# A change to a kernel

A Trainium2 kernel in raw Bass. Each change is traced through the code before it is run; then its result is given, and at the end why.

## The inputs

The reference program's inputs, by name, type and shape:

~~~text
x: float32 [64, 64, 128]
ctx_1024: float32 [64, 64, 128]
L0_attn_Wq: float32 [128, 64]
L0_attn_Wk: float32 [128, 16]
L0_attn_Wv: float32 [128, 32]
L0_attn_Wp: float32 [128, 128]
L0_attn_bp: float32 [128]
L0_xattn_igate_kernel: float32 [384, 8]
L0_xattn_igate_bias: float32 [8]
L0_xattn_fgate_kernel: float32 [384, 8]
L0_xattn_fgate_bias: float32 [8]
L0_xattn_outnorm_weight: float32 [8, 16]
L0_ffn_ternary_weight: int32 [128, 128]
L0_ffn_bias: float32 [128]
L0_ffn_act_scale: float32 []
L1_attn_Wqkv_w: float32 [384, 128]
L1_attn_Wqkv_b: float32 [384]
L1_attn_out_w: float32 [128, 128]
L1_attn_out_b: float32 [128]
L1_xattn_w_q: float32 [128, 128]
L1_xattn_b_q: float32 [128]
L1_xattn_w_k: float32 [128, 128]
L1_xattn_b_k: float32 [128]
L1_xattn_w_v: float32 [128, 128]
L1_xattn_b_v: float32 [128]
L1_xattn_w_o: float32 [128, 128]
L1_xattn_b_o: float32 [128]
L1_ffn_Wg: float32 [8, 128]
L1_ffn_W1: float32 [8, 341, 128]
L1_ffn_W2: float32 [8, 341, 128]
L1_ffn_W3: float32 [8, 128, 341]
~~~

## The kernel

This version passes the check below. Parts that the changes do not touch are left out, as marked.

~~~python
from contextlib import ExitStack
import concourse.bass as bass
from concourse import mybir
ALU = mybir.AluOpType
ACT = mybir.ActivationFunctionType
AX = mybir.AxisListType
F32 = mybir.dt.float32
BF16 = mybir.dt.bfloat16
U32 = mybir.dt.uint32
P = 128
SEQ = 64
TPC = 4
CW = TPC * P
NCH = 8
# ... lines 15 to 44 left out
def over_chunks(eng, chain, lens, prologue, body, epilogue=None):
    first, each = lens
    if chain:
        chain.at(0)
    prologue()
    body(0, 0, True)
    if chain:
        assert chain.n == first, (chain.n, first)
    with eng.Fori(0, (NCH - 2) // 2) as it:
        for u in range(2):
            if chain:
                chain.at(it * (2 * each) + (u * each + first))
            body(it * 2 + (1 + u), (1 + u) % 2, True)
            if chain:
                assert chain.n == each, (chain.n, each)
    if chain:
        chain.at((NCH - 2) * each + first)
    body(NCH - 1, (NCH - 1) % 2, False)
    if epilogue:
        epilogue()
def behind(c, u, i, lag, steps, what):
# ... lines 66 to 68 left out
    elif not is_first(c):
# ... lines 70 to 74 left out
def is_first(c):
    return isinstance(c, int) and c == 0
# ... lines 77 to 79 left out
class Attn:
# ... lines 81 to 100 left out
    def base(self, c):
        n = len(self.phases)
        if is_first(c):
            return n
        return (c - 1) * len(self.orders["mid"]) + (n + len(self.orders["first"]))
    def use(self, c, key):
        kind = "first" if is_first(c) else "last" if isinstance(c, int) and c == NCH - 1 else "mid"
        return self.base(c) + self.orders[kind].index(key)
    def prep(self, c, phase):
        if is_first(c):
# ... lines 111 to 114 left out
def decoder(nc, x_in, ctx_in, c32, c16, attn_w, ml_w, ffn_w, ffn_t, ffn_s, moe_g, moe_w1, moe_w2, moe_w3, out):
# ... lines 116 to 118 left out
    with ExitStack() as stack:
# ... lines 120 to 127 left out
        ffw = sb("ffw", [P, P + 1])
# ... lines 129 to 137 left out
        xT = sb("xT", [P, 2, CW])
# ... lines 139 to 146 left out
        tmp = sb("tmp", [P, 2, CW])
# ... lines 148 to 206 left out
        S = {}
        for st in stages:
            S[st.name] = {k: sem(f"{st.name}_{k}") for k in (
                "x_in0", "x_in1", "staged", "x_norm", "x_kept", "mix_full", "mix_free", "k_spread0", "k_spread1", "score", "shifted", "prob",
                "recip", "scaled", "turned", "turned_out", "ctx_full", "ctx_done", "stat", "rstd", "dve")}
        M = {k: sem(f"m_{k}") for k in (
            "x_norm", "x_kept", "mix_full", "mix_free", "k_spread0", "k_spread1", "gate_abs", "gate_exp", "gate_ln", "gate_lf",
            "score", "decay", "prod", "turned", "turned_out", "ctx_full", "ctx_done", "nm", "enm", "a_up", "cum_up",
            "pool", "summed", "stat", "rstd", "dve", "var")}
        F = {k: sem(f"f_{k}") for k in (
            "x_norm", "x_kept", "x_turned", "quant", "out", "taken", "stat", "rstd", "dve")}
# ... lines 218 to 224 left out
        def _(sp):
# ... lines 226 to 247 left out
            for dst, src in ((wts[1], attn_w[1]), (wts[2], attn_w[2]), (mlw, ml_w), (ffw, ffn_w), (fft, ffn_t), (mog, moe_g), (w3, moe_w3)):
# ... lines 249 to 268 left out
            over_chunks(sp, None, (0, 0), lambda: ml_keys(0, 0),
                        lambda c, u, more: ml_keys(c + 1, 1 - u) if more else None)
            for st, before, n in ((stages[1], M["score"], TPC), (stages[2], S["a1"]["score"], 2 * stages[1].steps)):
# ... lines 272 to 274 left out
                over_chunks(sp, None, (0, 0), lambda: None,
# ... lines 276 to 287 left out
        def _(g):
# ... lines 289 to 291 left out
            def rstd_of(c, stat, done):
                g.wait_ge(stat, c + 1)
                g.tensor_tensor(rstd[:, bass.ts(c, TPC)], mv[:, bass.ts(c, TPC), 1], cst[:, C_HALF:C_HALF + TPC],
                                ALU.pow).then_inc(done, 1)
            def keep(c, u, s, bias):
                g.wait_ge(s["x_norm"], c + 1)
                dst = xres[:, bass.ts(c, TPC), :]
                src = xs[:, u, :].rearrange("p (n d) -> p n d", n=TPC)
                if bias is None:
                    g.tensor_copy(dst, src).then_inc(s["x_kept"], 1)
                else:
                    g.tensor_tensor(dst, src, spread(bias.unsqueeze(1), [P, TPC, P]), ALU.add).then_inc(s["x_kept"], 1)
            def stage(c, u, dst, free, done):
                if free is not None:
                    g.wait_ge(*free)
                g.tensor_copy(dst[u], ctxT[:, bass.ts(c, CW)]).then_inc(done, 1)
            def later_operands():
                g.wait_ge(w_in, N_W)
                for i in (1, 2):
                    g.tensor_scalar(wts[i][:, W_K:W_V], wts[i][:, W_K:W_V], stages[i].scale, None, ALU.mult).then_inc(scaled, 1)
                g.tensor_tensor(mlw[:, 16:32], mlw[:, 16:32], mlw[:, 32:48], ALU.add).then_inc(scaled, 1)
                g.tensor_scalar(fftf[:, :], fft[:, :], -1.0, None, ALU.add).then_inc(tern_f, 1)
                g.wait_ge(S["a0"]["mix_full"], stages[0].prep(NCH - 1, "ctx") + 1)
                g.memset(vm[:, :, :, :, :], 0.0).then_inc(M["cum_up"], 1)
                g.wait_ge(M["cum_up"], 1)
                for h2 in range(2):
                    g.memset(vm[h2 * SEQ:(h2 + 1) * SEQ, :, :, :, 64 + h2], 1.0).then_inc(M["cum_up"], 1)
                g.wait_ge(M["cum_up"], 3)
            def attn_start(st, wt):
                if st.kv_ctx:
                    stage(0, 0, ctx_st, None, S[st.name]["staged"])
                keep(0, 0, S[st.name], wt[:, W_BO:W_BO + P])
            def attention(st, wt, start_next=None):
                s = S[st.name]
                bias = wt[:, W_BO:W_BO + P]
                def prologue():
                    if st.first:
                        keep_first(0, 0)
                def keep_first(c, u):
                    g.wait_ge(s[f"x_in{u}"], of_parity(c, u, 32))
                    g.tensor_tensor(xres[:, bass.ts(c, TPC), :], xs[:, u, :].rearrange("p (n d) -> p n d", n=TPC),
                                    spread(bias.unsqueeze(1), [P, TPC, P]), ALU.add).then_inc(s["x_kept"], 2)
                def divide(n, i):
                    g.wait_ge(s["recip"], n + 1)
                    for h in range(HALVES):
                        p = prob[i % 2][:, h * CW:(h + 1) * CW].rearrange("p (a k) -> p a k", a=8)
                        g.tensor_tensor(p, p, spread(recip[i % 2][:, 8 * h:8 * h + 8].unsqueeze(2), [P, 8, SEQ]),
                                        ALU.mult).then_inc(s["scaled"], 1)
                def body(c, u, more):
                    for i in range(st.steps):
                        behind(c, u, i, 1, st.steps, lambda n, uu, k: divide(n, k))
                        if i == 0 and more:
                            if st.first:
                                keep_first(c + 1, 1 - u)
                            else:
                                if st.kv_ctx:
                                    stage(c + 1, 1 - u, ctx_st, None if is_first(c) else (s["mix_full"], st.base(c)), s["staged"])
                                keep(c + 1, 1 - u, s, bias)
                        if i == 3 and not is_first(c):
                            rstd_of(c - 1, s["stat"], s["rstd"])
                    if st.first and not more:
                        later_operands()
                def epilogue():
                    divide(NCH * st.steps - 1, st.steps - 1)
                    if start_next:
                        start_next()
                    rstd_of(NCH - 1, s["stat"], s["rstd"])
                over_chunks(g, None, (0, 0), prologue, body, epilogue)
            attention(stages[0], wts[0])
            chain = Chain(g, M["pool"])
            def ml_finish(c, u):
                hb3 = tmp[:, u, :].rearrange("p (g d) -> p g d", g=32)
                h3 = tmp[:, u, :].rearrange("p (t d) -> p t d", t=TPC)
                g.wait_ge(M["var"], c + 1)
                chain.link(g.tensor_tensor(hrs, hvar, cst[:, C_HALF:C_HALF + 32], ALU.pow))
                chain.link(g.tensor_tensor(hb3, hb3, head(hrs), ALU.mult))
                chain.link(g.tensor_tensor(h3, h3, spread(mlw[:, 64:64 + P].unsqueeze(1), [P, TPC, P]), ALU.mult))
                g.wait_ge(M["x_kept"], c + 1)
                g.tensor_tensor(xres[:, bass.ts(c, TPC), :], h3, xres[:, bass.ts(c, TPC), :], ALU.add).then_inc(M["summed"], 1)
                rstd_of(c, M["stat"], M["rstd"])
            def ml_body(c, u, more):
                if more:
                    stage(c + 1, 1 - u, kvst, None if is_first(c) else (M["mix_full"], (c + 1) * NP_), M["a_up"])
                    keep(c + 1, 1 - u, M, None)
                if not is_first(c):
                    ml_finish(c - 1, 1 - u)
            g.wait_ge(S["a0"]["mix_free"], stages[0].prep(NCH - 1, "ctx") + 1)
# ... lines 379 to 390 stand in the diff
            over_chunks(g, None, (0, 0), lambda: None,
                        lambda c, u, more: keep(c + 1, 1 - u, G, None) if more else None)
            with g.Fori(0, NCH) as c:
                rstd_of(c, G["var"], G["rstd"])
        @block.tensor
        def _(pe):
            pe.wait_ge(w_first, 48)
            def turn_chunk(u, src):
                for t in range(TPC):
                    mm = pe.transpose(psX[:, t * P:(t + 1) * P], src[:, t * P:(t + 1) * P], ident)
                return mm
            def values(src, wv):
                for t in range(TPC):
                    for h2 in range(2):
                        for b in range(2):
                            o = t * P + b * SEQ
                            mm = pe.matmul(psX[h2 * SEQ:(h2 + 1) * SEQ, o:o + SEQ], src[:, o:o + SEQ],
                                           wv[:, h2 * SEQ:(h2 + 1) * SEQ], start=True, stop=True)
                return mm
            def preparer(st, wt):
                s = S[st.name]
                def prepare(c, u, ph):
                    need(pe, s["mix_free"], st.prep(c, ph))
                    if ph == "x":
                        if st.first:
                            pe.wait_ge(s[f"x_in{u}"], of_parity(c, u, 32))
                        else:
                            pe.wait_ge(s["x_norm"], c + 1)
                        mm = turn_chunk(u, xs[:, u, :])
                    elif ph == "ctx":
                        mm = turn_chunk(u, ctx_st[u])
                    elif ph[0] in "kq":
                        if st.first and ph[0] == "k" and is_first(c):
                            pe.wait_ge(w_scaled, 1)
                        w = (W_K if ph[0] == "k" else W_Q) + P * int(ph[1])
                        src = ctxT[:, bass.ts(c, CW)] if st.kv_ctx and ph[0] == "k" else xT[:, u, :]
                        mm = pe.matmul(psX[:, :], wt[:, w:w + P], src, start=True, stop=True)
                    else:
                        if st.kv_ctx:
                            pe.wait_ge(s["staged"], c + 1)
                        mm = values(ctx_st[u] if st.kv_ctx else xT[:, u, :], wt[:, W_V:W_V + P])
                    mm.then_inc(s["mix_full"], 1)
                return prepare
            def attention(st, wt, begun=False, nxt=None):
                s, prepare = S[st.name], preparer(st, wt)
                ready = preparer(nxt, wts[stages.index(nxt)]) if nxt else None
                def score(c, u, i):
                    n = c * st.steps + i
                    r, t = divmod(i, TPC)
                    if not (is_first(c) and i < 2):
                        pe.wait_ge(s["prob"], n - 1)
                    bank = psS[i % 2]
                    if st.mask is not None:
                        m = cmask[:, P + SEQ * st.mask:P + SEQ * (st.mask + 1)]
                        for h in range(HALVES):
                            pe.matmul(bank[:, h * CW:(h + 1) * CW].rearrange("p (a k) -> p a k", a=8), cmask[:, 0:P],
                                      spread(m.unsqueeze(1), [P, 8, SEQ]), start=True, stop=False,
                                      skip_group_check=True)
                    if r:
                        pe.wait_ge(s["ctx_done"], n - 3)
                    if i == 0:
                        pe.wait_ge(s[f"k_spread{u}"], of_parity(c, u, 128))
                    for h in range(HALVES):
                        if i == 0:
                            pe.wait_ge(s["mix_free"], st.prep(c, f"q{h}") + 1)
                        for b in range(2):
                            o = t * P + b * SEQ
                            mm = pe.matmul(bank[b * SEQ:(b + 1) * SEQ, h * CW:(h + 1) * CW].rearrange("p (a k) -> p a k", a=8),
                                           q[:, u, h, o:o + SEQ], kbd[u][:, h, :, o:o + SEQ],
                                           start=st.mask is None, stop=True, skip_group_check=True)
                        mm.then_inc(s["score"], 1)
                def turn(n, i):
                    need(pe, s["turned_out"], n)
                    for j in range(8):
                        if j % 4 == 0:
                            pe.wait_ge(s["scaled"], n * 2 + (1 + j // 4))
                        mm = pe.transpose(psT[:, j * P:(j + 1) * P], prob[i % 2][:, j * P:(j + 1) * P], ident)
                    mm.then_inc(s["turned"], 1)
                def mix(n, u, i, c=None):
                    if i == 0:
# ... lines 471 to 488 left out
                def slot(c, u, i, at, more):
                    ph = st.slots.get((i, at))
                    if ph == "out" and not is_first(c):
# ... lines 492 to 518 left out
                over_chunks(pe, None, (0, 0), lambda: [prepare(0, 0, ph) for ph in st.phases if not begun], body, epilogue)
            attention(stages[0], wts[0])
            def ml_prepare(c, u, ph):
                n = c * NP_ + MP.index(ph)
                need(pe, M["mix_free"], n)
                if ph == "x":
                    pe.wait_ge(M["x_norm"], c + 1)
                    mm = turn_chunk(u, xs[:, u, :])
                elif ph == "v":
                    mm = values(kvst[u], cst[:, C_PV:C_PV + P])
                elif ph == "pre":
                    pe.wait_ge(M["a_up"], c + 1)
                    for t in range(TPC):
                        o = psX[:, t * 16:(t + 1) * 16]
                        pe.matmul(o, xT[:, u, t * P:(t + 1) * P], mlw[:, 0:16], start=True, stop=False)
                        mm = pe.matmul(o, kvst[u][:, t * P:(t + 1) * P], mlw[:, 16:32], start=False, stop=True)
                elif ph == "cum":
                    pe.wait_ge(M["gate_lf"], c + 1)
                    mm = pe.matmul(psX[:, 0:32], cst[:, C_CUM:C_CUM + P], lf.rearrange("p t g -> p (t g)"), start=True, stop=True)
                elif ph == "a":
                    mm = pe.transpose(psX[0:32, 0:P], agate, ident)
                else:
                    mm = pe.transpose(psX[:, 0:P], gT[:, P:2 * P], ident)
                mm.then_inc(M["mix_full"], 1)
            def ml_score(c, u, t):
# ... lines 544 to 553 left out
                for b in range(2):
                    o = t * P + b * SEQ
                    pe.matmul(bank[b * SEQ:(b + 1) * SEQ, 0:CW].rearrange("p (a k) -> p a k", a=8),
                              xT[:, u, o:o + SEQ], kbd[u][:, 0, :, o:o + SEQ], start=True, stop=True,
# ... lines 558 to 581 left out
            def ml_body(c, u, more):
                for i in range(TPC):
                    ml_score(c, u, i)
                    behind(c, u, i, 1, TPC, lambda n, uu, k: ml_turn(n, k))
                    if more and (i, 0) in MSLOT:
                        ml_prepare(c + 1, 1 - u, MSLOT[i, 0])
                    behind(c, u, i, 2, TPC, ml_mix)
                    if more and (i, 1) in MSLOT:
                        ml_prepare(c + 1, 1 - u, MSLOT[i, 1])
# ... lines 591 to 596 left out
            over_chunks(pe, None, (0, 0), lambda: [ml_prepare(0, 0, ph) for ph in MP], ml_body, ml_epilogue)
# ... lines 598 to 600 left out
            def ff_turn(c, u):
                pe.wait_ge(F["x_norm"], c + 1)
                if not (isinstance(c, int) and c < 2):
                    pe.wait_ge(F["quant"], c - 1)
                for t in range(TPC):
                    mm = pe.transpose(psS[u][:, t * P:(t + 1) * P], xs[:, u, t * P:(t + 1) * P], ident)
                mm.then_inc(F["x_turned"], 1)
            def ff_body(c, u, more):
                pe.wait_ge(F["quant"], c + 1)
                need(pe, F["taken"], c)
                for t in range(TPC):
                    mm = pe.matmul(psV[:, t * P:(t + 1) * P], xT[:, u, t * P:(t + 1) * P], ffT[:, :], start=True, stop=True)
                mm.then_inc(F["out"], 1)
                if more:
                    ff_turn(c + 1, 1 - u)
            over_chunks(pe, None, (0, 0), lambda: ff_turn(0, 0), ff_body)
# ... lines 617 to 625 left out
            def g_body(c, u, more):
                pe.wait_ge(G["x_up"], c * 2 + 1)
                need(pe, G["logit_up"], c)
                for t in range(TPC):
                    mm = pe.matmul(psX[:, t * NEXP:(t + 1) * NEXP], xT[:, u, t * P:(t + 1) * P], mog[:, :], start=True, stop=True)
# ... lines 631 to 635 left out
            over_chunks(pe, None, (0, 0), lambda: None, g_body)
# ... lines 637 to 673 left out
        def _(act):
            def preparer(st, wt):
                s = S[st.name]
                def prepare(c, u, ph):
# ... lines 678 to 680 left out
                    if ph == "x":
                        ins = act.copy(xT[:, u, :], psX[:, :])
# ... lines 683 to 700 left out
            def attention(st, wt, begun=False, nxt=None):
                s, prepare = S[st.name], preparer(st, wt)
                ready = preparer(nxt, wts[stages.index(nxt)]) if nxt else None
                def exps(c, i):
                    n = c * st.steps + i
                    act.wait_ge(s["shifted"], n + 1)
                    if not (is_first(c) and i < 2):
# ... lines 708 to 727 left out
                def body(c, u, more):
                    for i in range(st.steps):
                        behind(c, u, i, 3, st.steps, context)
                        slot(c, u, i, 0, more)
                        behind(c, u, i, 2, st.steps, lambda n, uu, k: turned(n, k, is_first(c) and k < 2))
# ... lines 733 to 744 left out
                over_chunks(act, None, (0, 0), lambda: [prepare(0, 0, ph) for ph in st.phases if not begun], body, epilogue)
            act.wait_ge(zeroed, ZEROED)
            attention(stages[0], wts[0])
            def ml_prepare(c, u, ph):
                n = c * NP_ + MP.index(ph)
                if ph == "x":
                    act.wait_ge(M["mix_full"], n + 1)
                    act.copy(xT[:, u, :], psX[:, :]).then_inc(M["mix_free"], 1)
                elif ph == "pre":
                    act.wait_ge(M["gate_abs"], c + 1)
                    act.activation(flog, fabs, ACT.Exp).then_inc(M["gate_exp"], 1)
                    act.wait_ge(M["gate_exp"], c + 1)
                    act.activation(flog, flog, ACT.Ln, bias=1.0).then_inc(M["gate_ln"], 1)
                elif ph == "m":
                    act.wait_ge(M["nm"], c + 1)
                    act.activation(enm[u], enm[u], ACT.Exp).then_inc(M["enm"], TPC)
# ... lines 761 to 765 left out
            def ml_decay(c, t):
                n = c * TPC + t
                act.wait_ge(M["score"], n + 1)
                if not (is_first(c) and t < 2):
                    act.wait_ge(M["turned"], n - 1)
                act.activation(prob[t % 2][:, 0:CW], psS[t % 2][:, CW:2 * CW], ACT.Exp).then_inc(M["decay"], 1)
            def ml_body(c, u, more):
                for i in range(TPC):
                    ml_decay(c, i)
                    behind(c, u, i, 1, TPC, lambda n, uu, k: ml_turned(n, k, is_first(c) and k < 2))
                    for ph in (("x",), ("pre",), (), ("m",))[i]:
                        if more:
                            ml_prepare(c + 1, 1 - u, ph)
            over_chunks(act, None, (0, 0), lambda: [ml_prepare(0, 0, ph) for ph in MP], ml_body,
# ... lines 780 to 782 left out
            def g_body(c, u):
                act.wait_ge(G["x_turned"], c + 1)
                act.copy(xT[:, u, :], psS[u][:, 0:CW]).then_inc(G["x_up"], 1)
# ... lines 786 to 806 left out
        def _(dve):
# ... lines 808 to 820 left out
            def moments(chain, c, done):
                alone(dve)
                for t in range(TPC):
                    ins = dve.bn_stats(stats[:, t, :], xres[:, c * TPC + t, :])
                chain.link(ins)
                alone(dve)
                for t in range(TPC):
                    ins = dve.bn_aggr(mvs[:, t, :], stats[:, t, :])
                chain.link(ins)
                dve.tensor_scalar(mv[:, bass.ts(c, TPC), 0], mvs[:, :, 0], 0.0, None, ALU.add)
                dve.tensor_scalar(mv[:, bass.ts(c, TPC), 1], mvs[:, :, 1], LN_EPS, None, ALU.add).then_inc(done, 1)
# ... lines 832 to 841 left out
            def preparer(st, wt, prev):
                s = S[st.name]
                def prepare(c, u, ph):
                    if ph == "norm" and not st.first:
# ... lines 846 to 870 left out
            def attention(st, wt, prev, begun=(), nxt=None, norm_next=None):
# ... lines 872 to 885 left out
                def residual(c, use):
# ... lines 887 to 891 left out
                    moments(chain, c, s["stat"])
                def slot(c, u, i, at, more):
                    ph = st.slots.get((i, at))
                    if ph == "out" and not is_first(c):
# ... lines 896 to 898 left out
                def body(c, u, more):
                    for i in range(st.steps):
                        if i == 0 and more:
                            prepare(c + 1, 1 - u, "norm")
                        shift(c, i)
                        slot(c, u, i, 0, more)
                        behind(c, u, i, 1, st.steps, lambda n, uu, k: total(n, k))
                        slot(c, u, i, 1, more)
                def epilogue():
                    if norm_next:
                        norm_next()
                    total(NCH * st.steps - 1, st.steps - 1)
                    before_next(nxt, "v")
                    residual(NCH - 1, st.tail())
                    before_next(nxt, "q1")
                over_chunks(dve, chain, (2 * st.steps - 1, 2 * st.steps + 2),
                            lambda: [prepare(0, 0, ph) for ph in ["norm"] + st.phases if ph not in begun], body, epilogue)
            attention(stages[0], wts[0], None)
            chain = Chain(dve, M["dve"])
            def ml_prepare(c, u, ph):
                n = c * NP_ + MP.index(ph) if ph in MP else None
                if ph == "norm":
                    normalise(c, u, M, S["a0"]["rstd"])
                if ph == "lf":
                    dve.wait_ge(M["gate_ln"], c + 1)
                    dve.scalar_tensor_tensor(lf, pre[:, :, 8:16], 0.0, flog, ALU.min, ALU.subtract).then_inc(M["gate_lf"], 1)
                if ph in ("norm", "lf", "x"):
                    return
                dve.wait_ge(M["mix_full"], n + 1)
                if ph == "v":
                    src = psX[:, :].rearrange("p (t b j d) -> p t b j d", t=TPC, b=2, j=4)
                    for h2 in range(2):
                        rows = slice(h2 * SEQ, (h2 + 1) * SEQ)
                        for b in range(2):
                            o = h2 * 32 + b * 16
                            ins = dve.tensor_copy(vm[rows, u, :, :, o:o + 16], src[rows, :, b, :, :])
                    ins.then_inc(M["mix_free"], 1)
                elif ph == "pre":
                    dve.tensor_tensor(pre, psX[:, 0:64].rearrange("p (t g) -> p t g", t=TPC),
                                      spread(mlw[:, 48:64].unsqueeze(1), [P, TPC, 16]), ALU.add).then_inc(M["mix_free"], 1)
                    dve.wait_ge(M["mix_free"], n + 1)
                    dve.scalar_tensor_tensor(fabs, pre[:, :, 8:16], -1.0, pre[:, :, 8:16], ALU.mult, ALU.min).then_inc(M["gate_abs"], 1)
                elif ph == "cum":
                    chain.link(dve.tensor_copy(cum, psX[:, 0:32]))
                    dve.tensor_tensor(agate.rearrange("p (t g) -> p t g", t=TPC), pre[:, :, 0:8],
                                      cum.rearrange("p (t g) -> p t g", t=TPC), ALU.subtract).then_inc(M["mix_free"], 1)
                elif ph == "a":
                    chain.link(dve.tensor_copy(aT, psX[0:32, 0:P]))
                    chain.link(dve.tensor_tensor_scan(MT, cst[0:32, C_RST:C_RST + P], aT, 0.0, ALU.add, ALU.max))
                    a4 = aT.rearrange("p (b k) -> p b k", b=2).unsqueeze(2)
                    d4 = cst[0:32, C_DEL:C_DEL + 8].unsqueeze(1).unsqueeze(3)
                    dve.tensor_tensor(abd[0:32, u, :, :, :], spread(a4, [32, 2, 8, SEQ]), spread(d4, [32, 2, 8, SEQ]),
                                      ALU.mult).then_inc(M["mix_free"], 1)
                else:
                    dve.tensor_scalar(negM[u], psX[:, 0:32].rearrange("p (t g) -> p t g", t=TPC), -1.0, None,
                                      ALU.mult).then_inc(M["mix_free"], 1)
                    dve.wait_ge(M["mix_free"], n + 1)
                    dve.tensor_tensor(enm[u], negM[u], cum.rearrange("p (t g) -> p t g", t=TPC), ALU.subtract)\
                       .then_inc(M["nm"], 1)
            def ml_ctx(n, u, t):
                hb = tmp[:, u, :].rearrange("p (t h d) -> p t h d", t=TPC, h=8)
                dve.wait_ge(M["ctx_full"], n + 1)
                pv = psV[:, 0:264].rearrange("p (j k) -> p j k", j=4)
                nr = nrm.rearrange("p (j k) -> p j k", j=4)
                if t == 0:
                    dve.wait_ge(M["enm"], n + 4)
                en = enm[u][:, t, :].rearrange("p (j k) -> p j k", j=4)
                chain.link(dve.scalar_tensor_tensor(nr, pv[:, :, 64:66], -1.0, en, ALU.mult, ALU.max))
                chain.link(dve.tensor_tensor(nr, pv[:, :, 64:66], nr, ALU.max))
                chain.link(dve.tensor_scalar(nrm, nrm, 1e-6, None, ALU.add))
                chain.link(dve.reciprocal(nrm, nrm))
                for b in range(2):
                    rows = slice(b * SEQ, (b + 1) * SEQ)
                    src = pv[rows, :, 0:64].rearrange("p j (h b d) -> p j h b d", h=2, b=2)[:, :, :, b, :]
                    rec = nrm[rows, :].rearrange("p (j h) -> p j h", j=4).unsqueeze(3)
                    ins = dve.tensor_tensor(hb[rows, t, :, :].rearrange("p (j h) d -> p j h d", j=4), src,
                                            spread(rec, [SEQ, 4, 2, 16]), ALU.mult)
                ins.then_inc(M["ctx_done"], 1)
            def ml_heads(c, u):
                hb3 = tmp[:, u, :].rearrange("p (g d) -> p g d", g=32)
                sq3 = tmp2[:, :].rearrange("p (g d) -> p g d", g=32)
                dve.wait_ge(M["ctx_done"], c * TPC + TPC)
                chain.link(dve.tensor_reduce(hmu, hb3, AX.X, ALU.add))
                chain.link(dve.tensor_scalar(hmu, hmu, 1.0 / 16, None, ALU.mult))
                chain.link(dve.tensor_tensor(hb3, hb3, head(hmu), ALU.subtract))
# ... lines 984 to 1000 stand in the diff
                        ml_prepare(c + 1, 1 - u, MSLOT[i, 1])
                    behind(c, u, i, 2, TPC, ml_ctx)
                    if more and i < 3 and (i, 1) in MSLOT:
                        ml_prepare(c + 1, 1 - u, MSLOT[i, 1])
                    if more and i == 1:
                        ml_prepare(c + 1, 1 - u, "lf")
                    if i == 1 and not is_first(c):
                        ml_heads(c - 1, 1 - u)
                    if i == 3 and not is_first(c):
                        ml_moments(c - 1)
            def ff_weights():
                dve.wait_ge(w_in, N_W)
                scale, finite = Chain(dve, scl_done), scl[:, 3:4]
                scale.link(dve.memset(scl[:, 1:3], 0.0))
                scale.link(dve.tensor_scalar(scl[:, 4:5], scl[:, 0:1], 1e-5, None, ALU.max))
                scale.link(dve.reciprocal(scl[:, 5:6], scl[:, 4:5]))
                scale.link(dve.tensor_scalar(scl[:, 6:7], scl[:, 4:5], FMAX, None, ALU.is_le))
                scale.link(dve.tensor_tensor(finite, scl[:, 0:1], scl[:, 0:1], ALU.is_equal))
                scale.link(dve.tensor_tensor(finite, finite, scl[:, 6:7], ALU.mult))
                scale.link(dve.copy_predicated(scl[:, 1:2], finite.bitcast(U32), scl[:, 4:5]))
                dve.copy_predicated(scl[:, 2:3], finite.bitcast(U32), scl[:, 5:6]).then_inc(scl_up, 1)
                dve.wait_ge(scl_up, 1)
                dve.wait_ge(tern_T, 1)
                dve.tensor_copy(ffT[:, :], psX[:, 0:P])
            def ml_epilogue():
                ml_ctx(NCH * TPC - 2, 1, 2)
# ... lines 1027 to 1040 stand in the diff
            def ff_body(c, u, more):
                if more:
                    normalise(c + 1, 1 - u, F, M["rstd"])
                else:
                    dve.wait_ge(F["x_kept"], NCH - 1)
                    normalise(0, 0, S["a1"], F["rstd"])
                dve.wait_ge(F["x_kept"], c + 1)
                dve.wait_ge(F["out"], c + 1)
                dve.tensor_tensor(xres[:, bass.ts(c, TPC), :], psV[:, :].rearrange("p (n d) -> p n d", n=TPC),
                                  xres[:, bass.ts(c, TPC), :], ALU.add).then_inc(F["taken"], 1)
                dve.wait_ge(F["taken"], c + 1)
# ... lines 1052 to 1057 stand in the diff
                if not (isinstance(c, int) and c < 2):
                    dve.wait_ge(G["x_turned"], c - 1)
                    dve.wait_ge(G["x_kept"], c - 1)
                for t in range(TPC):
                    n = c * TPC + t
                    ins = dve.tensor_scalar(xs[:, u, t * P:(t + 1) * P], xres[:, n, :], mv[:, n, 0:1],
                                            rstd[:, bass.ts(n, 1)], ALU.subtract, ALU.mult)
                ins.then_inc(G["x_norm"], 1)
            cross = preparer(stages[2], wts[2], S["a1"]["rstd"])
            attention(stages[1], wts[1], F["rstd"], begun=("norm",), nxt=cross, norm_next=lambda: cross(0, 0, "norm"))
            attention(stages[2], wts[2], S["a1"]["rstd"], begun=["norm"] + stages[2].phases, norm_next=lambda: g_norm(0, 0))
            chain = Chain(dve, G["dve"])
            iota = spread(cst[:, C_IOTA:C_IOTA + 8].unsqueeze(1), [P, NT, NEXP])
            def each(a):
                return spread(a.unsqueeze(2), [P, NT, NEXP])
            def g_body(c, u, more):
                if more:
                    g_norm(c + 1, 1 - u)
                dve.wait_ge(G["logit"], c + 1)
                dve.tensor_copy(gl[:, bass.ts(c, TPC), :], psX[:, 0:32].rearrange("p (t g) -> p t g", t=TPC))\
                   .then_inc(G["logit_up"], 1)
            over_chunks(dve, None, (0, 0), lambda: None, g_body)
            dve.wait_ge(G["logit_up"], NCH)
            chain.link(dve.tensor_reduce(gm, gl, AX.X, ALU.max))
            chain.link(dve.tensor_tensor(g1, gl, each(gm), ALU.is_equal))
            dve.tensor_tensor(gate[:, :, :], gl, each(gm), ALU.subtract).then_inc(G["shift"], 1)
            chain.link(dve.tensor_tensor(g1, g1, iota, ALU.mult))
            chain.link(dve.tensor_reduce(gn, g1, AX.X, ALU.max))
            chain.link(dve.tensor_tensor(g1, iota, each(gn), ALU.is_equal))
            chain.link(dve.scalar_tensor_tensor(g2, g1, -1e30, gl, ALU.mult, ALU.add))
            chain.link(dve.tensor_reduce(gn, g2, AX.X, ALU.max))
            chain.link(dve.tensor_tensor(g2, g2, each(gn), ALU.is_equal))
            chain.link(dve.tensor_tensor(g2, g2, iota, ALU.mult))
            chain.link(dve.tensor_reduce(gn, g2, AX.X, ALU.max))
            chain.link(dve.tensor_tensor(g2, iota, each(gn), ALU.is_equal))
            chain.link(dve.tensor_tensor(g1, g1, g2, ALU.add))
            dve.wait_ge(G["exp"], 1)
            chain.link(dve.tensor_tensor(g1, g1, gate[:, :, :], ALU.mult))
            chain.link(dve.tensor_reduce(gn, g1, AX.X, ALU.add))
            chain.link(dve.reciprocal(gn, gn))
            chain.link(dve.tensor_tensor(gate[:, :, :], g1, each(gn), ALU.mult))
            NU = NEXP * 3
            fin = Chain(dve, G["fin"])
            def take(c, e, first):
                dve.wait_ge(G["out"], c * NEXP + e + 1)
                if first and e == 0:
                    dve.wait_ge(G["x_kept"], NCH)
                else:
                    dve.wait_ge(G["taken"], c * NEXP + e)
                for t in range(TPC):
                    n = c * TPC + t
                    ins = dve.scalar_tensor_tensor(xres[:, n, :], psT[:, (e % 2) * CW + t * P:(e % 2) * CW + (t + 1) * P],
                                                   gate[:, n, e:e + 1], xres[:, n, :], ALU.mult, ALU.add)
                ins.then_inc(G["taken"], 1)
            def out_moments(c):
                take(c, NEXP - 1, False)
                dve.wait_ge(G["taken"], (c + 1) * NEXP)
                moments(fin, c, G["var"])
            def out_norm(c):
                dve.wait_ge(G["rstd"], c + 1)
                for t in range(TPC):
                    n = c * TPC + t
                    ins = dve.tensor_scalar(xres[:, n, :], xres[:, n, :], mv[:, n, 0:1], rstd[:, bass.ts(n, 1)],
                                            ALU.subtract, ALU.mult)
                ins.then_inc(G["normed"], 1)
            def expert_chunk(c, first):
                for k in range(NU):
                    n = c * NU + k
                    e, p = divmod(k, 3)
                    m = HCS[p]
                    dve.wait_ge(G["sil"], n + 1)
                    dve.wait_ge(G["h2"], n + 1)
                    if p == 0 and not (first and e < 2):
                        dve.wait_ge(G["out"], c * NEXP + e - 1)
                    dve.tensor_tensor(hid(e % 2, p)[0:m, :], sil(k % 2)[0:m, :], psS[k % 2][0:m, CW:2 * CW],
                                      ALU.mult).then_inc(G["hid"], 1)
                    if k >= 5 and k % 3 == 2:
                        take(c, k // 3 - 1, first)
                    if k == 2 and not first:
                        out_moments(c - 1)
# ... lines 1138 to 1146 left out
def kernel(**inputs):
# ... lines 1148 to 1201 left out
    ffw = np.zeros((P, P + 1), f32)
    ffw[:, 0:P] = i["L0_ffn_bias"]
# ... lines 1204 to 1227 left out
    arrays = {
        "x": i["x"].reshape(-1, P), "ctx": i["ctx_1024"].reshape(-1, P), "c32": c, "c16": m16,
        "w_a0": b0, "w_a1": b1, "w_a2": b2, "w_ml": ml, "w_ff": ffw,
# ... lines 1231 to 1244 left out
~~~

## The check

Each version is built for the chip and then run in the instruction-level simulator with its race detector on. The run must end, and the outputs must be finite and agree with the reference within bounds. A version can fail by a data race, a semaphore race, a deadlock, NaN or inf, wrong values, a read of memory that it has not written, or a refusal by the build. The simulator fills memory that was never written with NaN and refuses most reads of bytes that still belong to an earlier tile.

## Change 1, to the kernel above

~~~diff
--- before.py
+++ after.py
@@ -379,12 +379,12 @@
             for u in range(2):
                 g.wait_ge(S["a0"][f"k_spread{u}"], 128 * NCH // 2)
             over_chunks(g, chain, (0, 3), lambda: [stage(0, 0, kvst, None, M["a_up"]), keep(0, 0, M, None)],
-                        ml_body, lambda: ml_finish(NCH - 1, 1))
+                        ml_body)
             def ff_body(c, u, more):
                 if more:
                     keep(c + 1, 1 - u, F, ffw[:, 0:P])
                 rstd_of(c, F["stat"], F["rstd"])
-            over_chunks(g, None, (0, 0), lambda: keep(0, 0, F, ffw[:, 0:P]), ff_body)
+            over_chunks(g, None, (0, 0), lambda: [keep(0, 0, F, ffw[:, 0:P]), ml_finish(NCH - 1, 1)], ff_body)
             attn_start(stages[1], wts[1])
             attention(stages[1], wts[1], lambda: attn_start(stages[2], wts[2]))
             attention(stages[2], wts[2], lambda: keep(0, 0, G, None))
@@ -984,17 +984,18 @@
                 chain.link(dve.tensor_tensor(sq3, hb3, hb3, ALU.mult))
                 chain.link(dve.tensor_reduce(hvar, sq3, AX.X, ALU.add))
                 dve.tensor_scalar(hvar, hvar, 1.0 / 16, 1e-6, ALU.mult, ALU.add).then_inc(M["var"], 1)
+            ml_chain = chain
             def ml_moments(c):
                 dve.wait_ge(M["summed"], c + 1)
-                moments(chain, c, M["stat"])
+                moments(ml_chain, c, M["stat"])
             def ml_body(c, u, more):
                 for i in range(TPC):
+                    if more and i == 0:
+                        ml_prepare(c + 1, 1 - u, "norm")
                     n = c * TPC + i
                     dve.wait_ge(M["decay"], n + 1)
                     dve.scalar_tensor_tensor(prob[i % 2][:, 0:CW], psS[i % 2][:, 0:CW], 0.25, prob[i % 2][:, 0:CW],
                                              ALU.mult, ALU.mult).then_inc(M["prod"], 1)
-                    if more and i == 0:
-                        ml_prepare(c + 1, 1 - u, "norm")
                     if more and (i, 0) in MSLOT:
                         ml_prepare(c + 1, 1 - u, MSLOT[i, 0])
                     if more and i == 3:
@@ -1027,14 +1028,13 @@
                 ml_ctx(NCH * TPC - 1, 1, 3)
                 ml_heads(NCH - 1, 1)
                 ff_weights()
-                ml_moments(NCH - 1)
             over_chunks(dve, chain, (3 + 3 + 8, 3 + 16 + 5 + 2),
                         lambda: [ml_prepare(0, 0, ph) for ph in ("norm", "x", "pre", "lf", "cum", "a", "v", "m")],
                         ml_body, ml_epilogue)
             chain = Chain(dve, F["dve"])
             def ff_quantise(c, u):
                 dve.wait_ge(F["x_turned"], c + 1)
-                qn = tmp[:, u, :]
+                qn = xT[:, u, :]
                 chain.link(dve.tensor_scalar(qn, psS[u][:, 0:CW], scl[:, 2:3], ROUND, ALU.mult, ALU.add))
                 chain.link(dve.tensor_scalar(qn, qn, -ROUND, 127.0, ALU.add, ALU.min))
                 dve.tensor_scalar(xT[:, u, :], qn, -127.0, scl[:, 1:2], ALU.max, ALU.mult).then_inc(F["quant"], 1)
@@ -1052,6 +1052,8 @@
                 moments(chain, c, F["stat"])
                 if more:
                     ff_quantise(c + 1, 1 - u)
+                if is_first(c):
+                    ml_moments(NCH - 1)
             over_chunks(dve, chain, (2 + 2 + 2, 2 + 2), lambda: [normalise(0, 0, F, M["rstd"]), ff_quantise(0, 0)], ff_body)
             def g_norm(c, u):
                 dve.wait_ge(S["a2"]["rstd"], c + 1)
~~~

### Trace

1. The diff, in order.
   - Pool: `ml_finish(NCH - 1, 1)` moves from the ML epilogue into the FF prologue, after `keep(0, 0, F, ...)`. It touches tmp[1], hvar, hrs, xres chunk 7, and M var, pool, summed, stat and rstd.
   - DVE: `ml_chain = chain` is added, and `moments` in `ml_moments` uses it.
   - DVE: "norm" moves ahead of the wait on `M["decay"]`. It touches xs, xres and M x_norm.
   - DVE: `ml_moments(NCH - 1)` moves from the ML epilogue to the end of FF body 0.
   - DVE: `qn` becomes `xT[:, u, :]` instead of tmp.

2. Does the Pool chain keep its numbers? The last ML body starts with `chain.at(18)`, and `ml_finish(6)` makes links 1 to 3. The FF call passes None, so no `at` intervenes, and `ml_finish(7)` makes links 4 to 6 as in the old epilogue. The pool totals are the same.

3. Do the DVE counts hold? The first FF part has `ff_quantise(0)` 2, `moments(0)` 2 and `ff_quantise(1)` 2, which is 6 = 2+2+2. The two links of the moved moments go to `ml_chain`, on M["dve"]. Without that name they would make 8. Middle FF bodies make 4. The ML sums 14 and 26 are unchanged. `ml_chain` is the object the ML code used, with its last base still set.

4. Is there a cycle at the boundary?
   - DVE: `ml_heads(7)` gives var 8; `normalise(0, 0, F, ...)` needs M rstd 1 and gives F x_norm 1.
   - Pool: keep(0) gives F x_kept 1; `ml_finish(7)` passes var 8, gives summed 8, then stops at M stat 8.
   - DVE body 0: normalise(1) needs M rstd 2; x_kept 1 is present; out 1 comes from PE after quant 1; x_turned 2 comes from PE after x_norm 2. Then `ml_moments(7)` finds summed 8 and gives stat 8.
   - Pool gives M rstd 8, then does keep(1) and F rstd 1. DVE body 1 needs x_kept 2 only after this.
   - `normalise(7)` in body 6 needs M rstd 8, by then given. No cycle.

5. Does tmp[1] collide? Pool now multiplies there while DVE runs FF. The FF lines no longer name tmp, `normalise` fills xs, and DVE passes summed 8 in body 0, before any stage a1 code. The move and the `qn` change fit together.

6. Is xT a legal home for `qn`? `sb("xT", [P, 2, CW])` and `sb("tmp", [P, 2, CW])` give the same shape and the same default type, so adding and removing ROUND keeps its precision. The last operation reads and writes identical addresses, and a link separates it from the second. The Trainium skill warns of partial overlap in the two-port mode; this overlap is exact.

7. Who still reads xT[u] at the first write? `ff_quantise(c+1)` refills the half read by PE for c-1. `dve.wait_ge(F["out"], c + 1)` stands before it, and matmuls complete in program order by the Trainium skill's TensorE page. For chunk 0, x_turned 1 comes after all ML matmuls. For chunk 1, out 1 does the same. Closed.

8. What did the lost early wait on summed 8 protect? FF writes xs[0], then xs[1], last read by Pool in M keep(6) and keep(7). DVE waited on summed 7 in `ml_moments(6)` of ML body 7. Pool issues keep(7) in body 6, before `ml_finish(6)` in body 7 gives summed 7. Each Q7 core takes its share in order, so completion of the later instruction on all cores covers keep(7). PE's turns of both halves were consumed through mix_full.

9. Can the earlier "norm" overwrite live xs? At c=0 it fills xs[1], and a0's reads of it precede DVE's consumed mix_full and the final residual; the residual's waits are left out. At c=3 it fills xs[0], last used by chunk 2. DVE passed summed 2 in body 2, issued by Pool in its body 2 after keep(3), hence after keep(2). The a0 rstd wait is met by Pool's completed a0 stage, not by the product being delayed. The guards inside `normalise` are left out, but the printed order needs no decay.

10. Do the two moments share scratch badly? F moments(0) reads mvs last in its two tensor_scalars. Two quantise links follow, then the bn_stats link, before the new bn_aggr writes mvs. mv chunk 7 is distinct from chunk 0. `ffT`, written in `ff_weights`, reaches PE through quant 1, raised by a later DVE instruction behind completed links.

11. Forecast: it should pass. The riskiest new access is FF's write of xs[1] with no wait for summed 8, closed by summed 7 behind keep(7). Next is Pool's late use of tmp[1], closed by `qn = xT[:, u, :]` and `dve.wait_ge(M["summed"], c + 1)`. The unseen guards of `normalise` leave some doubt.

Verdict before the run: it passes the check (chance of passing: 85 in 100).

### Result

The version passed the check.

## Why change 1 passed

A near version failed with a data race:

~~~text
RaceCondition: Single-core race (core 0)
WRITE(tmp) without proper synchronization with prior op WRITE(tmp) which is Pool instruction #150, but this WRITE is only synchronized with Pool instructions through #148.
Prior Instruction I-841 :  PL TensorTensor wait:S[m_pool]>=22 out=[dt.float32@tmp_set+512:[[1024, 128], [1, 512]]] in=[dt.float32@tmp_set+512:[[1024, 128], [1, 512]], dt.float32@small_set+744:[[1024, 128], [1, 32], [0, 16]]] op=AluOpType.mult  update:S[m_pool]++1
[cut]
~~~

From that version to this one:

~~~diff
--- before.py
+++ after.py
@@ -1035,5 +1035,5 @@
             def ff_quantise(c, u):
                 dve.wait_ge(F["x_turned"], c + 1)
-                qn = tmp[:, u, :]
+                qn = xT[:, u, :]
                 chain.link(dve.tensor_scalar(qn, psS[u][:, 0:CW], scl[:, 2:3], ROUND, ALU.mult, ALU.add))
                 chain.link(dve.tensor_scalar(qn, qn, -ROUND, 127.0, ALU.add, ALU.min))
~~~

The weakest place is tmp[1]. `ml_finish(NCH - 1, 1)` now runs on Pool behind FF `keep(0, 0, F, ...)`. DVE does not wait for summed 8 until `ml_moments(NCH - 1)`, the last item of FF body 0. `ff_quantise(1, 1)` comes before it in that body.

In the near version that call wrote `qn = tmp[:, u, :]`. The message names the Pool multiply with `wait:S[m_pool]>=22` and output `tmp_set+512`. Since 7 × 3 + 1 = 22, this is the hb3 multiply of chunk 7, in tmp[1]. DVE was ordered only through Pool #148, and the multiply is #150; #148 is likely `keep(0, 0, F, ...)`, reached through `dve.wait_ge(F["x_kept"], c + 1)`. The DVE write is cut from the message; likely it is the first quantise instruction of chunk 1.

`qn = xT[:, u, :]` removes that pair. The new target is safe: PE's ML reads of xT precede F x_turned 1, and later reads are covered by `dve.wait_ge(F["out"], c + 1)`. Before the change, the wait for summed 8 in the ML epilogue stood ahead of all FF quantising and protected tmp.

The deciding rule comes from the code and the message: two engines' accesses to the same bytes, at least one of them a write, need a wait chain between them.

On a chip. No chip run of this version is shown, and a pass in the simulator leaves that open.

The trace in hindsight. The forecast was right. Step 5 decided it: Pool still multiplies in tmp[1] during FF, and the printed FF lines no longer use tmp. Step 7 closes the new home of `qn`. The counts hold: Pool base 18, then 21 after chunk 6 and 24 after chunk 7; DVE FF 6 and 4; ML 14 and 26.

Step 11 ranked the xs[1] write first and tmp[1] second; the near version's race was on tmp. Step 5 did not place `ff_quantise(1, 1)` ahead of the wait for summed 8. Steps 4 and 9 rest partly on left-out lines, the guards in `normalise` and the residual's waits. The pass settles those doubts for the simulator's race detector.

To carry over. When the last use of a scratch buffer on one engine is delayed into the next phase, and the other engine's wait on it moves too, list every write of that scratch ahead of the wait's new place. When such a write is redirected, check the last readers of its new target.
